# A change to a kernel

A Trainium2 kernel in raw Bass. Each change is traced through the code before it is run; then its result is given, and at the end why.

## The inputs

The reference program's inputs, by name, type and shape:

~~~text
L0_attn_x: float32 [4, 2048, 256]
L0_attn_Wq: float32 [256, 256]
L0_attn_bq: float32 [256]
L0_attn_Wk: float32 [256, 256]
L0_attn_bk: float32 [256]
L0_attn_Wv: float32 [256, 256]
L0_attn_bv: float32 [256]
L0_attn_Wo: float32 [256, 256]
L0_attn_bo: float32 [256]
L0_ffn_w_gate: float32 [704, 256]
L0_ffn_w_up: float32 [704, 256]
L0_ffn_w_down: float32 [256, 704]
~~~

## The kernel

This version passes the check below. Parts that the changes do not touch are left out, as marked.

~~~python
from contextlib import ExitStack
import concourse.bass as bass
from concourse import mybir
ALU = mybir.AluOpType
ACT = mybir.ActivationFunctionType
AX = mybir.AxisListType
F32 = mybir.dt.float32
F32R = mybir.dt.float32r
BF16 = mybir.dt.bfloat16
U32 = mybir.dt.uint32
P = 128
B, N, D = 4, 2048, 256
HEADS, DH = 16, 16
BLK = 64
DC = D // P
FF = 704
FC = -(-FF // P)
FL = FF - (FC - 1) * P
QB = 16
SCALE = DH ** -0.5
# ... lines 21 to 30 left out
MAGIC = 1.5 * 2.0 ** 22
EXPONENT = 0x7F800000
SHORT = 1.0 - 2.0 ** -22
class Tile:
    def __init__(self, pair, c):
        self.n = pair * 2 + c
        self.half = pair + c // 2
        self.odd = c % 2
def wait(eng, sem, count):
    if not isinstance(count, int) or count > 0:
        eng.wait_ge(sem, count)
def wait_from(eng, sem, t, back, per, k):
    if not isinstance(t.n, int) or t.n >= back:
        eng.wait_ge(sem, (t.n - back) * per + k)
def run_steps(eng, steps, lag, step):
    fill = lag + lag % 2 + 2
    for s in range(fill):
        step(lambda k, s=s: Tile(0, s - k) if s >= k else None)
    with eng.Fori(fill // 2, steps // 2) as pair:
        for c in range(2):
            step(lambda k, c=c: Tile(pair, c - k))
    for s in range(steps, steps + lag):
        step(lambda k, s=s: Tile(0, s - k) if s - k < steps else None)
def each_of_block(a):
    return a.rearrange("p (b o) -> p b o", o=1).broadcast_to([a.shape[0], a.shape[1], QB])
# ... lines 56 to 60 left out
def project(nc, x, wq, bq, wk, bk, wv, bv, parts, v_scr):
    TOK = 512
    TILES = B * N // TOK
    PER = N // TOK
    SUB = TOK // P
    QK = 2 * DC
    with ExitStack() as ctx:
        sb = lambda n, s, d: ctx.enter_context(nc.sbuf_tensor("pr_" + n, s, d))
        ps = lambda n, s, d: ctx.enter_context(nc.psum_tensor("pr_" + n, s, d))
        sem = lambda n: ctx.enter_context(nc.semaphore("pr_" + n))
        ident = sb("ident", [P, P], F32)
# ... lines 72 to 74 left out
        bias = sb("bias", [P, QK], F32)
        bvb = sb("bvb", [P, D], F32)
        x_in = sb("x_in", [P, 2, SUB, D], F32)
        xT_hi = sb("xT_hi", [P, 2, DC, TOK], F32R)
        xT_lo = sb("xT_lo", [P, 2, DC, TOK], F32R)
        part = [sb(f"part{i}", [P, 2, QK, TOK], BF16) for i in range(3)]
        rest = sb("rest", [P, QK, TOK], F32)
        v_out = sb("v_out", [P, 2, SUB, D], F32)
        xT_ps = ps("xT_ps", [P, DC, TOK], F32)
# ... lines 84 to 88 left out
        x_loaded = [sem(f"x_loaded{i}") for i in range(2)]
        xT_done, xT_hi_done, xT_lo_done = sem("xT_done"), sem("xT_hi_done"), sem("xT_lo_done")
# ... lines 91 to 94 left out
        stored = [sem(f"stored{i}") for i in range(2)]
# ... lines 96 to 108 left out
            def step(at):
                if t := at(0):
                    wait(sp, xT_done, t.n - 1)
                    sp.dma_start(x_in[:, t.odd], x_t[t.n]).then_inc(x_loaded[t.odd], 16)
                if t := at(2):
                    b, tt = t.n // PER, t.n % PER
                    sp.wait_ge(part0_done, t.n * QK + QK)
                    sp.wait_ge(part1_done, t.n * QK + QK)
                    sp.wait_ge(part2_done, t.n * QK + QK)
                    for i in range(3):
                        for c in range(QK):
                            sp.dma_start(parts[i, c // DC, b, c % DC, :, bass.ts(tt, TOK)],
                                         part[i][:, t.odd, c]).then_inc(stored[t.odd], 16)
                    sp.wait_ge(v_added, t.n + 1)
                    for s in range(SUB):
                        sp.dma_start(v_scr[b, :, bass.ds(tt * TOK + s * P, P), :].rearrange("g p r -> p g r"),
                                     v_out[:, t.odd, s].rearrange("p (g r) -> p g r", g=HG)
                                     ).then_inc(stored[t.odd], 16)
# ... lines 127 to 132 left out
            def step(at):
                if t := at(1):
                    wait(pool, stored[t.odd], t.half * 16 * STORES)
                    for c in range(QK):
                        pool.wait_ge(part1_done, t.n * QK + c + 1)
                        pool.tensor_tensor(part[2][:, t.odd, c], rest[:, c], part[1][:, t.odd, c],
                                           ALU.subtract).then_inc(part2_done, 1)
# ... lines 140 to 177 left out
            def step(at):
                if t := at(0):
                    act.wait_ge(xT_done, t.n + 1)
                    wait(act, v_done, t.n - 1)
                    act.copy(xT_hi[:, t.odd], xT_ps[:]).then_inc(xT_hi_done, 1)
                if t := at(1):
                    wait(act, stored[t.odd], t.half * 16 * STORES)
                    for c in range(QK):
                        act.wait_ge(qk_done, t.n * QK + c + 1)
                        act.activation(part[0][:, t.odd, c], qk_ps[:, c], ACT.Identity,
                                       bias=bias[:, c:c + 1]).then_inc(part0_done, 1)
                    for c in range(QK):
                        act.wait_ge(rest_done, t.n * QK + c + 1)
                        act.copy(part[1][:, t.odd, c], rest[:, c]).then_inc(part1_done, 1)
# ... lines 192 to 199 left out
            def step(at):
                if t := at(0):
                    dve.wait_ge(xT_hi_done, t.n + 1)
                    dve.tensor_tensor(xT_lo[:, t.odd], xT_ps[:], xT_hi[:, t.odd].bitcast(F32),
                                      ALU.subtract).then_inc(xT_lo_done, 1)
                if t := at(1):
                    for c in range(QK):
                        dve.wait_ge(part0_done, t.n * QK + c + 1)
                        wait(dve, part2_done, t.n * QK + c + 1 - QK)
                        dve.scalar_tensor_tensor(rest[:, c], qk_ps[:, c], bias[:, c:c + 1],
                                                 part[0][:, t.odd, c], ALU.add, ALU.subtract
                                                 ).then_inc(rest_done, 1)
                    dve.wait_ge(v_done, t.n + 1)
                    wait(dve, stored[t.odd], t.half * 16 * STORES)
                    dve.tensor_tensor(v_out[:, t.odd], v_ps[:],
                                      bvb[:].rearrange("p (o d) -> p o d", o=1).broadcast_to([P, SUB, D]),
                                      ALU.add).then_inc(v_added, 1)
            run_steps(dve, TILES, 1, step)
def attend(nc, parts, v_scr, attn_scr):
    AU, BU, CH = 10 * GH, 5 * GH, 4
    CP = PAIRS // CH
    WIN = 3 * BLK
    VC = DH + 1
# ... lines 223 to 232 left out
    with ExitStack() as ctx:
        sb = lambda n, s, d: ctx.enter_context(nc.sbuf_tensor("at_" + n, s, d))
        ps = lambda n, s, d: ctx.enter_context(nc.psum_tensor("at_" + n, s, d))
        sem = lambda n: ctx.enter_context(nc.semaphore("at_" + n))
        ident = sb("ident", [P, P], F32)
# ... lines 238 to 260 left out
        ident_ready, preset = sem("ident_ready"), sem("preset")
# ... lines 262 to 275 left out
        PRESETS, BUF_PRESETS = 5, 8
# ... lines 277 to 392 left out
                    clear(tiles[:, :, 0:BLK], "low")
# ... lines 394 to 402 left out
        def _(pe):
# ... lines 404 to 433 left out
            def exp_unit(g, buf, u):
# ... lines 435 to 441 left out
                if c < 0:
                    for t in range(1, PAIRS + 1):
                        last = pe.matmul(out[:, (t - 1) * BLK:t * BLK], k[:, t * P:(t + 1) * P],
                                         q[:, 0:BLK], start=True, stop=True)
                else:
                    for off, col, first, n in TILES_OF_CHUNK:
                        t, query = c * CP + off, c * CP * P + first
                        last = pe.matmul(out[:, col:col + n], k[:, t * P:(t + 1) * P],
                                         q[:, query:query + n], start=True, stop=True)
                last.then_inc(exp_full, 1)
            def values(g, buf, c, first, until):
# ... lines 453 to 467 left out
                for n in range(first, until):
                    v, t, pr, src, dst = terms[n]
                    for j in range(GH):
                        last = pe.matmul(o_ps[32 * j:32 * j + VC, dst], v[:, t, j], pr[:, j, src],
# ... lines 472 to 474 left out
            def turn_values(g, c, has_next):
# ... lines 476 to 479 left out
                for i in range(CP):
                    last = pe.transpose(t_ps[:, i * P:(i + 1) * P], oT[c % 2][:, i * P:(i + 1) * P], ident[:])
# ... lines 482 to 517 left out
        def _(act):
            def exponentiate(g, u):
# ... lines 520 to 523 left out
                if c < 0:
                    act.activation(prob0[:, j], exp_ps[u % 2][:], ACT.Exp,
                                   scale=SCALE).then_inc(exp_done, 1)
                else:
                    act.activation(prob[c % 2][:, j], exp_ps[u % 2][:], ACT.Exp,
                                   scale=SCALE).then_inc(exp_done, 1)
# ... lines 530 to 547 left out
        def _(dve):
# ... lines 549 to 564 left out
            def split_maxima(g):
# ... lines 566 to 580 left out
                dve.scalar_tensor_tensor(m0_lo[M:M + GH], m0[M:M + GH], -1.0, m0_hi[M:M + GH],
                                         ALU.mult, ALU.subtract).then_inc(m_split, 1)
            def normalise(g, c):
                dve.wait_ge(oT_done, g * CH + c + 1)
                heads = t_ps[:].rearrange("p (t j r) -> p t j r", t=CP, j=GH)
                dve.reciprocal(rsum[:], heads[:, :, :, DH]).then_inc(normed, 1)
                dve.wait_ge(normed, (g * CH + c) * 2 + 1)
                wait(dve, attn_out[c], g * 16)
                dve.tensor_tensor(attn[:, c].rearrange("p t (j d) -> p t j d", j=GH), heads[:, :, :, 0:DH],
                                  rsum[:].rearrange("p t (j o) -> p t j o", o=1).broadcast_to([P, CP, GH, DH]),
                                  ALU.mult).then_inc(normed, 1)
# ... lines 592 to 603 left out
                            normalise(g if c < 2 else g - 1, c)
            groups(dve, body)
            normalise(GROUPS - 1, 2)
            normalise(GROUPS - 1, 3)
def finish(nc, x, wo, bo, w_gate, w_up, w_down, attn_scr, out):
    TILES = B * N // P
# ... lines 610 to 616 stand in the diff
        sem = lambda n: ctx.enter_context(nc.semaphore("fi_" + n))
        ident = sb("ident", [P, P], F32)
        eps = sb("eps", [P, 1], F32)
        half = sb("half", [P, 1], F32)
# ... lines 621 to 626 stand in the diff
        with ExitStack() as wctx:
            wsb = lambda n, s, d: wctx.enter_context(nc.sbuf_tensor("wt_" + n, s, d))
# ... lines 629 to 634 stand in the diff
            tr_ps = [wctx.enter_context(nc.psum_tensor(f"wt_tr_ps{i}", [P, 512], F32)) for i in range(4)]
            ready, loaded, zeroed = wsem("ident_ready"), wsem("loaded"), wsem("zeroed")
            wo_hi_done, wo_lo_done = wsem("wo_hi_done"), wsem("wo_lo_done")
            quant, scaled, turned, hi_done, lo_done = (wsem("quant"), wsem("scaled"), wsem("turned"), wsem("hi_done"), wsem("lo_done"))
            WQ = 8
            wblock = wctx.enter_context(nc.Block())
            turns = []
            for src, hi, lo in ((0, wg_hi, wg_lo), (1, wu_hi, wu_lo)):
                for c in range(DC):
                    for r in range(FC):
                        rows = P if r < FC - 1 else FL
                        turns.append((src, r * D + c * P, P, rows, hi[:, c, r * P:r * P + rows],
                                      lo[:, c, r * P:r * P + rows]))
            for r in range(FC):
                for c in range(DC):
                    cols = P if r < FC - 1 else FL
                    turns.append((2, c * FF + r * P, cols, P, wd_hi[0:cols, r, c * P:(c + 1) * P],
                                  wd_lo[0:cols, r, c * P:(c + 1) * P]))
            @wblock.sync
            def _(sp):
                sp.wait_ge(zeroed, 2)
                for i, w in enumerate((w_gate, w_up)):
                    sp.dma_start(raw[i][:, 0:(FC - 1) * D].rearrange("p (r d) -> p r d", d=D),
                                 w[0:(FC - 1) * P].rearrange("(r p) d -> p r d", p=P)).then_inc(loaded, 16)
                    sp.dma_start(raw[i][0:FL, (FC - 1) * D:], w[(FC - 1) * P:]).then_inc(loaded, 16)
# ... lines 660 to 662 left out
                sp.dma_start(bob[:], bo.rearrange("(o d) -> o d", o=1).broadcast_to([P, D])).then_inc(loaded, 16)
            @wblock.gpsimd
            def _(pool):
                for i in range(2):
                    pool.memset(raw[i][FL:P, (FC - 1) * D:], 0.0).then_inc(zeroed, 1)
                pool.wait_ge(zeroed, 2)
                pool.memset(half[:], -0.5).then_inc(zeroed, 1)
# ... lines 670 to 675 stand in the diff
                dve.wait_ge(loaded, 16 * 7)
                for w in range(3):
                    cols = GW if w < 2 else DW
                    nb = cols // QB
                    base = w * WQ
                    blocks = lambda a: a[:, 0:cols].rearrange("p (b q) -> p b q", q=QB)
                    wide = each_of_block
                    neg, rec = sm[:, 0, 0:nb], sm[:, 1, 0:nb]
                    if w:
                        dve.wait_ge(scaled, w)
                    dve.tensor_reduce(neg, blocks(raw[w]), AX.X, ALU.max,
                                      apply_absolute_value=True).then_inc(quant, 1)
                    dve.wait_ge(quant, base + 1)
                    dve.tensor_scalar(neg, neg, -1.0 / 6.0, -1e-12, ALU.mult, ALU.min).then_inc(quant, 1)
                    dve.wait_ge(quant, base + 2)
                    dve.reciprocal(rec, neg).then_inc(quant, 1)
                    dve.wait_ge(quant, base + 3)
                    dve.scalar_tensor_tensor(blocks(xn), blocks(raw[w]), -SHORT, wide(rec),
                                             ALU.mult, ALU.mult).then_inc(quant, 1)
                    dve.wait_ge(quant, base + 4)
                    dve.tensor_scalar(pw[:, 0:cols].bitcast(U32), xn[:, 0:cols].bitcast(U32), EXPONENT,
                                      None, ALU.bitwise_and).then_inc(quant, 1)
                    dve.wait_ge(quant, base + 5)
                    dve.tensor_scalar(pw[:, 0:cols], pw[:, 0:cols], 1.0, MAGIC, ALU.max,
                                      ALU.mult).then_inc(quant, 1)
                    dve.wait_ge(quant, base + 6)
                    dve.tensor_tensor(xn[:, 0:cols], xn[:, 0:cols], pw[:, 0:cols], ALU.add).then_inc(quant, 1)
                    dve.wait_ge(quant, base + 7)
                    dve.tensor_tensor(xn[:, 0:cols], pw[:, 0:cols], xn[:, 0:cols],
# ... lines 705 to 711 stand in the diff
                    dve.wait_ge(hi_done, n + 1)
                    dve.tensor_tensor(lo, tr_ps[n % 4][0:m, 0:rows], hi.bitcast(F32),
                                      ALU.subtract).then_inc(lo_done, 1)
            @wblock.scalar
# ... lines 716 to 721 stand in the diff
            @wblock.tensor
            def _(pe):
                pe.wait_ge(ready, 2)
                pe.wait_ge(scaled, 3)
                for n, (src, col, m, rows, hi, lo) in enumerate(turns):
                    if n >= 4:
                        pe.wait_ge(lo_done, n - 3)
# ... lines 729 to 1036 stand in the diff
    attn_scr = nc.dram_tensor("attn_scr", [B, HG, N, GROWS], F32, kind="Internal").ap()
    project(nc, x, wq, bq, wk, bk, wv, bv, parts, v_scr)
    attend(nc, parts, v_scr, attn_scr)
    finish(nc, x, wo, bo, w_gate, w_up, w_down, attn_scr, out)
_INS = ['L0_attn_x', 'L0_attn_Wq', 'L0_attn_bq', 'L0_attn_Wk', 'L0_attn_bk', 'L0_attn_Wv', 'L0_attn_bv',
        'L0_attn_Wo', 'L0_attn_bo', 'L0_ffn_w_gate', 'L0_ffn_w_up', 'L0_ffn_w_down']
def kernel(**inputs):
# ... lines 1044 to 1053 left out
    out = nc.dram_tensor("out_dram", (B, N, D), _mybir.dt.float32, kind="ExternalOutput").ap()
# ... lines 1055 to 1057 left out
~~~

## The check

Each version is built for the chip and then run in the instruction-level simulator with its race detector on. The run must end, and the outputs must be finite and agree with the reference within bounds. A version can fail by a data race, a semaphore race, a deadlock, NaN or inf, wrong values, a read of memory that it has not written, or a refusal by the build. The simulator fills memory that was never written with NaN and refuses most reads of bytes that still belong to an earlier tile.

## Change 1, to the kernel above

~~~diff
--- before.py
+++ after.py
@@ -610,7 +610,7 @@
     XB, HB = D // QB, FF // QB
     NA = 512
     NB = FF - NA
-    LN, LN2, QX, QH = 4, 4, 7, 9
+    LN, QX, QH = 3, 5, 7
     with ExitStack() as ctx:
         sb = lambda n, s, d: ctx.enter_context(nc.sbuf_tensor("fi_" + n, s, d))
         ps = lambda n, s, d: ctx.enter_context(nc.psum_tensor("fi_" + n, s, d))
@@ -621,6 +621,7 @@
         wo_raw = sb("wo_raw", [P, DC, D], F32)
         wo_hi, wo_lo = sb("wo_hi", [P, DC, D], F32R), sb("wo_lo", [P, DC, D], F32R)
         bob = sb("bob", [P, D], F32)
+        bo_hi, bo_hl, spread = sb("bo_hi", [P, D], F32R), sb("bo_hl", [P, D], F32R), sb("spread", [P, P], F32R)
         wg_hi, wg_lo = sb("wg_hi", [P, DC, FF], F32R), sb("wg_lo", [P, DC, FF], F32R)
         wu_hi, wu_lo = sb("wu_hi", [P, DC, FF], F32R), sb("wu_lo", [P, DC, FF], F32R)
         wd_hi, wd_lo = sb("wd_hi", [P, FC, D], F32R), sb("wd_lo", [P, FC, D], F32R)
@@ -629,6 +630,7 @@
             wsem = lambda n: wctx.enter_context(nc.semaphore("wt_" + n))
             GW = FC * D
             DW = DC * FF
+            part = wsb("part", [P, 1], F32)
             raw = [wsb("raw_g", [P, GW], F32), wsb("raw_u", [P, GW], F32), wsb("raw_d", [P, DW], F32)]
             xn, pw, sm = wsb("xn", [P, GW], F32), wsb("pw", [P, GW], F32), wsb("sm", [P, 2, GW // QB], F32)
             wq4 = [wsb("q4_g", [P, GW], F32), wsb("q4_u", [P, GW], F32), wsb("q4_d", [P, DW], F32)]
@@ -670,6 +672,8 @@
                 pool.wait_ge(zeroed, 3)
                 pool.memset(eps[:], EPS).then_inc(zeroed, 1)
                 pool.wait_ge(zeroed, 4)
+                pool.memset(part[:], 2.0 / P).then_inc(zeroed, 1)
+                pool.wait_ge(zeroed, 5)
                 make_identity(pool, ident, ready)
             @wblock.vector
             def _(dve):
@@ -705,7 +709,11 @@
                                       ALU.subtract).then_inc(quant, 1)
                     dve.wait_ge(quant, base + 8)
                     dve.tensor_tensor(blocks(wq4[w]), blocks(xn), wide(neg), ALU.mult).then_inc(scaled, 1)
-                dve.wait_ge(wo_hi_done, 1)
+                dve.memset(wd_hi[FL:P, FC - 1].bitcast(F32), 0.0)
+                dve.memset(wd_lo[FL:P, FC - 1].bitcast(F32), 0.0)
+                dve.wait_ge(wo_hi_done, 4)
+                dve.tensor_tensor(bo_hl[P // 2:], bob[P // 2:], bo_hi[P // 2:].bitcast(F32),
+                                  ALU.subtract).then_inc(wo_lo_done, 1)
                 dve.tensor_tensor(wo_lo[:], wo_raw[:], wo_hi[:].bitcast(F32),
                                   ALU.subtract).then_inc(wo_lo_done, 1)
                 for n, (src, col, m, rows, hi, lo) in enumerate(turns):
@@ -716,6 +724,10 @@
             def _(act):
                 act.wait_ge(loaded, 16 * 7)
                 act.copy(wo_hi[:], wo_raw[:]).then_inc(wo_hi_done, 1)
+                act.copy(bo_hi[:], bob[:]).then_inc(wo_hi_done, 1)
+                act.copy(bo_hl[0:P // 2], bob[0:P // 2]).then_inc(wo_hi_done, 1)
+                act.wait_ge(zeroed, 5)
+                act.activation(spread[:], part[:].broadcast_to([P, P]), ACT.Copy).then_inc(wo_hi_done, 1)
                 for n, (src, col, m, rows, hi, lo) in enumerate(turns):
                     act.wait_ge(turned, n + 1)
                     act.copy(hi, tr_ps[n % 4][0:m, 0:rows]).then_inc(hi_done, 1)
@@ -729,308 +741,300 @@
                     pe.transpose(tr_ps[n % 4][0:m, 0:P], wq4[src][:, col:col + m], ident[:]).then_inc(turned, 1)
         a_in = sb("a_in", [P, 2, D], F32)
         x_in = sb("x_in", [P, 2, D], F32)
-        xb = sb("xb", [P, 2, D], F32)
-        aT_hi, aT_lo = sb("aT_hi", [P, 2, DC, P], F32R), sb("aT_lo", [P, 2, DC, P], F32R)
+        ax_hi, ax_lo = sb("ax_hi", [P, 2, 2 * DC, P], F32R), sb("ax_lo", [P, 2, 2 * DC, P], F32R)
         res1 = sb("res1", [P, 2, D], F32)
         stats = sb("stats", [P, 2, 2, 8], F32)
-        rstd = sb("rstd", [P, 2, 2, 1], F32)
-        x1 = sb("x1", [P, 6, D], F32)
+        rstd = sb("rstd", [P, 2, 2, 3], F32)
+        x1 = sb("x1", [P, 2, D], F32)
+        x1_kept = sb("x1_kept", [P, TILES, D], F32)
         x_small = sb("x_small", [P, 2, 2, XB], F32)
-        xn, xp, xr = sb("xn", [P, 2, D], F32), sb("xp", [P, 2, D], F32), sb("xr", [P, 2, D], F32)
+        xn, xp, xm = sb("xn", [P, 2, D], F32), sb("xp", [P, 2, D], F32), sb("xm", [P, 2, D], F32)
         xq = sb("xq", [P, 2, D], F32)
-        xT_hi, xT_lo = sb("xT_hi", [P, 2, DC, P], F32R), sb("xT_lo", [P, 2, DC, P], F32R)
         silu = sb("silu", [P, 2, FF], F32)
         h = sb("h", [P, 2, FF], F32)
         h_small = sb("h_small", [P, 2, 2, HB], F32)
-        hn, hp, hr = sb("hn", [P, 2, FF], F32), sb("hp", [P, 2, FF], F32), sb("hr", [P, 2, FF], F32)
-        hq = sb("hq", [P, 2, FF], F32)
+        hn, hp, hm = sb("hn", [P, 2, FF], F32), sb("hp", [P, 2, FF], F32), sb("hm", [P, 2, FF], F32)
+        hq = sb("hq", [P, 2, FC * P], F32)
         hT_hi, hT_lo = sb("hT_hi", [P, 2, FC, P], F32R), sb("hT_lo", [P, 2, FC, P], F32R)
         res2 = sb("res2", [P, 2, D], F32)
         y_out = sb("y_out", [P, 2, D], F32)
-        magic_bias = sb("magic_bias", [P, 1], F32)
-        aT_ps = ps("aT_ps", [P, 512], F32)
-        xT_ps = ps("xT_ps", [P, 512], F32)
-        pr_ps = ps("pr_ps", [P, 512], F32)
+        magic = sb("magic", [P, 2], F32)
+        ax_ps = ps("ax_ps", [P, 2 * DC, P], F32)
+        wo_ps, down_ps = ps("wo_ps", [P, D], F32), ps("down_ps", [P, D], F32)
         g_ps, u_ps, gu_ps = ps("g_ps", [P, NA], F32), ps("u_ps", [P, NA], F32), ps("gu_ps", [P, 512], F32)
         hT_ps = ps("hT_ps", [P, 1024], F32)
-        aT = lambda c: aT_ps[:, c * P:(c + 1) * P]
-        magic_set = sem("magic_set")
+        hT_view = hT_ps[:, 0:FC * P].rearrange("p (c n) -> p c n", n=P)
+        preset = sem("preset")
         a_loaded = [sem(f"a_loaded{i}") for i in range(2)]
         x_loaded = [sem(f"x_loaded{i}") for i in range(2)]
-        xb_done = sem("xb_done")
-        aT_done, aT_hi_done, aT_lo_done = sem("aT_done"), sem("aT_hi_done"), sem("aT_lo_done")
-        wo_done, ln1 = sem("wo_done"), sem("ln1")
-        rstd1, rstd2 = sem("rstd1"), sem("rstd2")
-        quant_x, floor_x, xq_done = sem("quant_x"), sem("floor_x"), sem("xq_done")
-        xT_done, xT_hi_done, xT_lo_done = sem("xT_done"), sem("xT_hi_done"), sem("xT_lo_done")
+        kept = [sem(f"kept{i}") for i in range(2)]
+        axT_done, ax_hi_done, ax_lo_done = sem("axT_done"), sem("ax_hi_done"), sem("ax_lo_done")
+        wo_done, ln1, ln2 = sem("wo_done"), sem("ln1"), sem("ln2")
+        less1, less2 = sem("less1"), sem("less2")
+        rstd1, rstd2, x1_done, y_done = sem("rstd1"), sem("rstd2"), sem("x1_done"), sem("y_done")
+        quant_x, magic_x, grid_x, xq_done = sem("quant_x"), sem("magic_x"), sem("grid_x"), sem("xq_done")
         gate_up_done, silu_done = sem("gate_up_done"), sem("silu_done")
-        quant_h, floor_h, hq_done = sem("quant_h"), sem("floor_h"), sem("hq_done")
+        quant_h, magic_h, grid_h, hq_done = sem("quant_h"), sem("magic_h"), sem("grid_h"), sem("hq_done")
         hT_done, hT_hi_done, hT_lo_done = sem("hT_done"), sem("hT_hi_done"), sem("hT_lo_done")
-        down_done, ln2 = sem("down_done"), sem("ln2")
+        down_done = sem("down_done")
         stored = [sem(f"stored{i}") for i in range(2)]
+        PRESETS = 3
         block = ctx.enter_context(nc.Block())
-        PER = N // P
         x_t = x.rearrange("b (t p) d -> (b t) p d", p=P)
         out_t = out.rearrange("b (t p) d -> (b t) p d", p=P)
         a_t = attn_scr.rearrange("b g (t p) r -> b t p g r", p=P)
-        LAG = 5
-        x1_of = lambda t: x1[:, t.six]
-        def run6(eng, step):
-            class T6:
-                def __init__(self, six_i, c):
-                    self.n = six_i * 6 + c
-                    self.half = six_i * 3 + c // 2
-                    self.odd = c % 2
-                    self.six = c % 6
-            last6 = TILES // 6
-            for s in range(12):
-                step(lambda k, s=s: T6(0, s - k) if s >= k else None)
-            with eng.Fori(2, last6) as i:
-                for c in range(6):
-                    step(lambda k, c=c: T6(i, c - k))
-            for s in range(last6 * 6, TILES + LAG):
-                step(lambda k, s=s: T6(0, s - k) if s - k < TILES else None)
+        PER = N // P
+        LAG, XK = 11, 5
+        def transposed(at):
+            ta, tx = at(0), at(XK)
+            if ta:
+                return ta.n, ta.odd, slice(0, 2 * DC if tx else DC)
+            return (tx.n + XK, (tx.odd + XK) % 2, slice(DC, 2 * DC)) if tx else (None, None, None)
         @block.sync
         def _(sp):
             def step(at):
                 if t := at(0):
-                    wait(sp, aT_done, t.n - 1)
+                    wait(sp, axT_done, t.n - 1)
+                    wait_from(sp, ln1, t, 2, LN, 1)
                     sp.dma_start(a_in[:, t.odd].rearrange("p (g r) -> p g r", g=HG),
                                  a_t[t.n // PER, t.n % PER]).then_inc(a_loaded[t.odd], 16)
-                    wait(sp, xb_done, t.n - 1)
                     sp.dma_start(x_in[:, t.odd], x_t[t.n]).then_inc(x_loaded[t.odd], 16)
-                if t := at(5):
-                    sp.wait_ge(ln2, t.n * LN2 + 4)
+                if t := at(3):
+                    sp.wait_ge(x1_done, t.n + 1)
+                    sp.dma_start(x1_kept[:, t.n], x1[:, t.odd]).then_inc(kept[t.odd], 16)
+                if t := at(LAG + 1):
+                    sp.wait_ge(y_done, t.n + 1)
                     sp.dma_start(out_t[t.n], y_out[:, t.odd]).then_inc(stored[t.odd], 16)
-            run6(sp, step)
+            run_steps(sp, TILES, LAG + 1, step)
             for i in range(2):
                 sp.wait_ge(stored[i], 16 * TILES // 2)
         @block.tensor
         def _(pe):
-            def three(out_, left, right, first, last, kc=None):
+            def three(dst, left, right, first, last_):
                 (lh, ll), (rh, rl) = left, right
-                pe.matmul(out_, lh, rh, start=first, stop=False)
-                pe.matmul(out_, ll, rh, start=False, stop=False)
-                return pe.matmul(out_, lh, rl, start=False, stop=last)
+                pe.matmul(dst, lh, rh, start=first, stop=False)
+                pe.matmul(dst, ll, rh, start=False, stop=False)
+                return pe.matmul(dst, lh, rl, start=False, stop=last_)
+            pe.wait_ge(preset, PRESETS)
             def step(at):
-                if t := at(1):
-                    pe.wait_ge(aT_lo_done, t.n + 1)
-                    wait_from(pe, ln2, t, 5, LN2, 1)
-                    for c in range(DC):
-                        last = three(pr_ps[:, 0:D], (aT_hi[:, t.odd, c], aT_lo[:, t.odd, c]),
-                                     (wo_hi[:, c], wo_lo[:, c]), c == 0, c == DC - 1)
-                    last.then_inc(wo_done, 1)
+                n, odd, chunks = transposed(at)
+                if n is not None:
+                    wait(pe, ax_lo_done, n)
                 if t := at(0):
                     pe.wait_ge(a_loaded[t.odd], t.half * 16 + 16)
-                    wait(pe, aT_lo_done, t.n)
                     for c in range(DC):
-                        last = pe.transpose(aT(c), a_in[:, t.odd, c * P:(c + 1) * P], ident[:])
-                    last.then_inc(aT_done, 1)
-                if t := at(2):
+                        last = pe.transpose(ax_ps[:, c], a_in[:, t.odd, c * P:(c + 1) * P], ident[:])
+                if t := at(XK):
                     pe.wait_ge(xq_done, t.n + 1)
-                    wait(pe, xT_lo_done, t.n)
                     for c in range(DC):
-                        last = pe.transpose(xT_ps[:, c * P:(c + 1) * P], xq[:, t.odd, c * P:(c + 1) * P],
-                                            ident[:])
-                    last.then_inc(xT_done, 1)
-                if t := at(4):
+                        last = pe.transpose(ax_ps[:, DC + c], xq[:, t.odd, c * P:(c + 1) * P], ident[:])
+                if n is not None:
+                    last.then_inc(axT_done, 1)
+                if t := at(9):
                     pe.wait_ge(hq_done, t.n + 1)
-                    wait(pe, hT_lo_done, 2 * t.n)
+                    wait(pe, hT_lo_done, t.n)
                     for c in range(FC):
-                        rows = P if c < FC - 1 else FL
-                        last = pe.transpose(hT_ps[0:rows, c * P:(c + 1) * P],
-                                            hq[:, t.odd, c * P:c * P + rows], ident[:])
+                        last = pe.transpose(hT_view[:, c], hq[:, t.odd, c * P:(c + 1) * P], ident[:])
                     last.then_inc(hT_done, 1)
-                if t := at(5):
-                    pe.wait_ge(hT_lo_done, 2 * t.n + 2)
-                    if (t1 := at(1)) is not None:
-                        pe.wait_ge(ln1, t1.n * LN + 1)
-                    else:
-                        pe.wait_ge(ln1, (TILES - 1) * LN + 1)
-                        wait(pe, ln2, (t.n - 1) * LN2 + 1)
+                if t := at(1):
+                    pe.wait_ge(ax_lo_done, t.n + 1)
+                    wait_from(pe, ln1, t, 1, LN, 1)
+                    pe.matmul(wo_ps[:], spread[:], bo_hl[:], start=True, stop=False)
+                    for c in range(DC):
+                        last = three(wo_ps[:], (ax_hi[:, t.odd, c], ax_lo[:, t.odd, c]),
+                                     (wo_hi[:, c], wo_lo[:, c]), False, c == DC - 1)
+                    last.then_inc(wo_done, 1)
+                if t := at(10):
+                    pe.wait_ge(hT_lo_done, t.n + 1)
+                    wait_from(pe, ln2, t, 1, LN, 1)
                     for c in range(FC):
-                        rows = P if c < FC - 1 else FL
-                        last = three(pr_ps[:, 0:D], (hT_hi[0:rows, t.odd, c], hT_lo[0:rows, t.odd, c]),
-                                     (wd_hi[0:rows, c], wd_lo[0:rows, c]), c == 0, c == FC - 1)
+                        last = three(down_ps[:], (hT_hi[:, t.odd, c], hT_lo[:, t.odd, c]),
+                                     (wd_hi[:, c], wd_lo[:, c]), c == 0, c == FC - 1)
                     last.then_inc(down_done, 1)
-                if t := at(3):
-                    pe.wait_ge(xT_lo_done, t.n + 1)
+                if t := at(6):
+                    odd = (t.odd + XK) % 2
+                    pe.wait_ge(ax_lo_done, t.n + XK + 1)
                     wait_from(pe, quant_h, t, 1, QH, 2)
                     for dst, hi, lo, cols in ((g_ps[:], wg_hi, wg_lo, slice(0, NA)),
                                               (u_ps[:], wu_hi, wu_lo, slice(0, NA)),
                                               (gu_ps[:, 0:NB], wg_hi, wg_lo, slice(NA, FF)),
                                               (gu_ps[:, NB:2 * NB], wu_hi, wu_lo, slice(NA, FF))):
                         for c in range(DC):
-                            last = three(dst, (xT_hi[:, t.odd, c], xT_lo[:, t.odd, c]),
+                            last = three(dst, (ax_hi[:, odd, DC + c], ax_lo[:, odd, DC + c]),
                                          (hi[:, c, cols], lo[:, c, cols]), c == 0, c == DC - 1)
                         last.then_inc(gate_up_done, 1)
-            run6(pe, step)
+            run_steps(pe, TILES, LAG, step)
         @block.scalar
         def _(act):
-            act.wait_ge(magic_set, 1)
+            act.wait_ge(preset, PRESETS)
+            def less_mean(which, t, ln, less):
+                act.wait_ge(ln, t.n * LN + 3)
+                act.activation(rstd[:, which, t.odd, 1:2], stats[:, which, t.odd, 6:7], ACT.Copy,
+                               scale=-1.0).then_inc(less, 1)
+            def normalised(dst, src, which, t, rs, done):
+                act.wait_ge(rs, 3 * t.n + 3)
+                act.activation(dst, src, ACT.Identity, scale=rstd[:, which, t.odd, 0:1],
+                               bias=rstd[:, which, t.odd, 2:3]).then_inc(done, 1)
+            def magics(t, p_, m_, quant, per, count, used):
+                act.wait_ge(quant, t.n * per + per)
+                wait(act, used, t.n - 1)
+                act.activation(m_[:, t.odd], p_[:, t.odd], ACT.Relu, bias=magic[:, 0:1],
+                               scale=MAGIC).then_inc(count, 1)
+                act.wait_ge(count, 2 * t.n + 1)
+                act.activation(m_[:, t.odd], m_[:, t.odd], ACT.Identity, bias=magic[:, 1:2]).then_inc(count, 1)
             def step(at):
-                if t := at(0):
-                    act.wait_ge(aT_done, t.n + 1)
-                    wait(act, wo_done, t.n - 1)
-                    act.copy(aT_hi[:, t.odd], aT_ps[:, 0:D].rearrange("p (c n) -> p c n", c=DC)
-                             ).then_inc(aT_hi_done, 1)
                 if t := at(2):
-                    act.wait_ge(xT_done, t.n + 1)
-                    wait(act, gate_up_done, 4 * (t.n - 1))
-                    act.copy(xT_hi[:, t.odd], xT_ps[:, 0:D].rearrange("p (c n) -> p c n", c=DC)
-                             ).then_inc(xT_hi_done, 1)
-                if t := at(4):
-                    act.wait_ge(hT_done, t.n + 1)
-                    wait(act, down_done, t.n - 1)
-                    act.copy(hT_hi[:, t.odd, 0:FC - 1],
-                             hT_ps[:, 0:(FC - 1) * P].rearrange("p (c n) -> p c n", n=P)
-                             ).then_inc(hT_hi_done, 1)
-                    act.copy(hT_hi[0:FL, t.odd, FC - 1], hT_ps[0:FL, (FC - 1) * P:FC * P]
-                             ).then_inc(hT_hi_done, 1)
-                if t := at(3):
+                    less_mean(0, t, ln1, less1)
+                if t := at(11):
+                    less_mean(1, t, ln2, less2)
+                if t := at(7):
                     act.wait_ge(gate_up_done, 4 * t.n + 1)
                     wait_from(act, quant_h, t, 2, QH, 2)
                     act.activation(silu[:, t.odd, 0:NA], g_ps[:], ACT.Silu).then_inc(silu_done, 1)
                     act.wait_ge(gate_up_done, 4 * t.n + 4)
                     act.activation(silu[:, t.odd, NA:FF], gu_ps[:, 0:NB], ACT.Silu).then_inc(silu_done, 1)
-                if t := at(1):
-                    act.wait_ge(quant_x, t.n * QX + 5)
-                    act.activation(xr[:, t.odd], xp[:, t.odd], ACT.Relu, bias=magic_bias[:], scale=MAGIC
-                                   ).then_inc(floor_x, 1)
+                n, odd, chunks = transposed(at)
+                if n is not None:
+                    act.wait_ge(axT_done, n + 1)
+                    if at(0):
+                        wait(act, wo_done, n - 1)
+                    elif at(2):
+                        act.wait_ge(wo_done, TILES)
+                    if at(XK):
+                        wait(act, gate_up_done, 4 * (n - XK - 1))
+                    act.copy(ax_hi[:, odd, chunks], ax_ps[:, chunks]).then_inc(ax_hi_done, 1)
+                if t := at(9):
+                    act.wait_ge(hT_done, t.n + 1)
+                    wait(act, down_done, t.n - 1)
+                    act.copy(hT_hi[:, t.odd], hT_view).then_inc(hT_hi_done, 1)
+                if t := at(2):
+                    wait(act, kept[t.odd], t.half * 16)
+                    wait_from(act, quant_x, t, 2, QX, 4)
+                    normalised(x1[:, t.odd], res1[:, t.odd], 0, t, rstd1, x1_done)
+                if t := at(11):
+                    wait(act, stored[t.odd], t.half * 16)
+                    normalised(y_out[:, t.odd], res2[:, t.odd], 1, t, rstd2, y_done)
                 if t := at(3):
-                    act.wait_ge(quant_h, t.n * QH + 7)
-                    act.activation(hr[:, t.odd], hp[:, t.odd], ACT.Relu, bias=magic_bias[:], scale=MAGIC
-                                   ).then_inc(floor_h, 1)
-            run6(act, step)
+                    magics(t, xp, xm, quant_x, QX, magic_x, xq_done)
+                if t := at(7):
+                    magics(t, hp, hm, quant_h, QH, magic_h, hq_done)
+            run_steps(act, TILES, LAG, step)
         @block.gpsimd
         def _(pool):
-            pool.memset(magic_bias[:], -MAGIC).then_inc(magic_set, 1)
-            def inverse_root(variance, which, t, ln, sem_):
+            pool.memset(magic[:, 0:1], -MAGIC).then_inc(preset, 1)
+            pool.memset(magic[:, 1:2], MAGIC).then_inc(preset, 1)
+            pool.memset(hq[:, :, FF:], 0.0).then_inc(preset, 1)
+            pool.wait_ge(preset, PRESETS)
+            def inverse_root(which, t, ln, less, count):
+                root, times = rstd[:, which, t.odd, 0:1], rstd[:, which, t.odd, 2:3]
                 pool.wait_ge(ln, t.n * LN + 3)
-                pool.tensor_tensor(rstd[:, which, t.odd], variance, eps[:], ALU.add).then_inc(sem_, 1)
-                pool.wait_ge(sem_, 2 * t.n + 1)
-                pool.tensor_tensor(rstd[:, which, t.odd], rstd[:, which, t.odd], half[:],
-                                   ALU.pow).then_inc(sem_, 1)
+                pool.tensor_tensor(root, stats[:, which, t.odd, 7:8], eps[:], ALU.add).then_inc(count, 1)
+                pool.wait_ge(count, 3 * t.n + 1)
+                pool.tensor_tensor(root, root, half[:], ALU.pow).then_inc(count, 1)
+                pool.wait_ge(less, t.n + 1)
+                pool.wait_ge(count, 3 * t.n + 2)
+                pool.tensor_tensor(times, root, rstd[:, which, t.odd, 1:2], ALU.mult).then_inc(count, 1)
+            def to_grid(t, n_, m_, q_, small, magic_done, count, later, turned, done):
+                n, m = n_[:, t.odd], m_[:, t.odd]
+                blocks = lambda a: a.rearrange("p (b q) -> p b q", q=QB)
+                pool.wait_ge(magic_done, 2 * t.n + 2)
+                pool.tensor_tensor(n, m, n, ALU.add).then_inc(count, 1)
+                pool.wait_ge(count, 2 * t.n + 1)
+                pool.tensor_tensor(n, m, n, ALU.subtract).then_inc(count, 1)
+                wait_from(pool, turned, t, 2, 1, later + 1)
+                pool.wait_ge(count, 2 * t.n + 2)
+                pool.tensor_tensor(blocks(q_), blocks(n), each_of_block(small[:, t.odd, 0]),
+                                   ALU.mult).then_inc(done, 1)
             def step(at):
-                if t := at(1):
-                    inverse_root(stats[:, 0, t.odd, 7:8], 0, t, ln1, rstd1)
-                if t := at(0):
-                    pool.wait_ge(x_loaded[t.odd], t.half * 16 + 16)
-                    wait_from(pool, ln1, t, 2, LN, 1)
-                    pool.tensor_tensor(xb[:, t.odd], x_in[:, t.odd], bob[:], ALU.add).then_inc(xb_done, 1)
-                if t := at(5):
-                    inverse_root(stats[:, 1, t.odd, 7:8], 1, t, ln2, rstd2)
-                if t := at(1):
-                    pool.wait_ge(quant_x, t.n * QX + 7)
-                    wait(pool, xT_done, t.n - 1)
-                    pool.tensor_tensor(xq[:, t.odd].rearrange("p (b q) -> p b q", q=QB),
-                                       xn[:, t.odd].rearrange("p (b q) -> p b q", q=QB),
-                                       each_of_block(x_small[:, t.odd, 0]),
-                                       ALU.mult).then_inc(xq_done, 1)
-                if t := at(3):
-                    pool.wait_ge(quant_h, t.n * QH + 9)
-                    wait(pool, hT_done, t.n - 1)
-                    pool.tensor_tensor(hq[:, t.odd].rearrange("p (b q) -> p b q", q=QB),
-                                       hn[:, t.odd].rearrange("p (b q) -> p b q", q=QB),
-                                       each_of_block(h_small[:, t.odd, 0]),
-                                       ALU.mult).then_inc(hq_done, 1)
-            run6(pool, step)
+                if t := at(2):
+                    inverse_root(0, t, ln1, less1, rstd1)
+                if t := at(11):
+                    inverse_root(1, t, ln2, less2, rstd2)
+                if t := at(4):
+                    to_grid(t, xn, xm, xq[:, t.odd], x_small, magic_x, grid_x, XK, axT_done, xq_done)
+                if t := at(8):
+                    to_grid(t, hn, hm, hq[:, t.odd, 0:FF], h_small, magic_h, grid_h, 0, hT_done, hq_done)
+            run_steps(pool, TILES, LAG, step)
         @block.vector
         def _(dve):
             blocks = lambda a: a.rearrange("p (b q) -> p b q", q=QB)
-            wide = each_of_block
-            def moments(which, t, total, left, right, count, per):
-                st = stats[:, which, t.odd]
-                dve.tensor_tensor(total, left, right, ALU.add).then_inc(count, 1)
-                dve.wait_ge(count, t.n * per + 1)
-                dve.bn_stats(st[:, 0:6], total).then_inc(count, 1)
-            def aggregate(which, t, count):
-                st = stats[:, which, t.odd]
-                dve.bn_aggr(st[:, 6:8], st[:, 0:6]).then_inc(count, 1)
-            def scales(small, src, count, base):
-                neg, rec = small[:, 0], small[:, 1]
-                dve.tensor_reduce(neg, blocks(src), AX.X, ALU.max, apply_absolute_value=True
+            def low(dst, turned, hi, hi_done, n, done):
+                dve.wait_ge(hi_done, n + 1)
+                dve.tensor_tensor(dst, turned, hi.bitcast(F32), ALU.subtract).then_inc(done, 1)
+            def reduce_blocks(small, src, count):
+                dve.tensor_reduce(small[:, 0], blocks(src), AX.X, ALU.max, apply_absolute_value=True
+                                  ).then_inc(count, 1)
+            def minus_scales(small, count, base):
+                dve.wait_ge(count, base)
+                dve.tensor_scalar(small[:, 0], small[:, 0], -1.0 / 6.0, -1e-12, ALU.mult, ALU.min
                                   ).then_inc(count, 1)
                 dve.wait_ge(count, base + 1)
-                dve.tensor_scalar(neg, neg, -1.0 / 6.0, -1e-12, ALU.mult, ALU.min).then_inc(count, 1)
-                dve.wait_ge(count, base + 2)
-                dve.reciprocal(rec, neg).then_inc(count, 1)
-                dve.wait_ge(count, base + 3)
-            def quotient(n_, p_, src, small, count, base):
-                dve.scalar_tensor_tensor(blocks(n_), blocks(src), -SHORT, wide(small[:, 1]),
+                dve.reciprocal(small[:, 1], small[:, 0]).then_inc(count, 1)
+            def quotient(n_, src, small, count, base):
+                dve.wait_ge(count, base)
+                dve.scalar_tensor_tensor(blocks(n_), blocks(src), -SHORT, each_of_block(small[:, 1]),
                                          ALU.mult, ALU.mult).then_inc(count, 1)
-                dve.wait_ge(count, base + 1)
+            def power(n_, p_, count, base):
+                dve.wait_ge(count, base)
                 dve.tensor_scalar(p_.bitcast(U32), n_.bitcast(U32), EXPONENT, None,
                                   ALU.bitwise_and).then_inc(count, 1)
-            def to_grid(n_, p_, r_, count, base):
-                dve.scalar_tensor_tensor(p_, r_, MAGIC, n_, ALU.add, ALU.add).then_inc(count, 1)
-                dve.wait_ge(count, base + 1)
-                dve.scalar_tensor_tensor(n_, r_, MAGIC, p_, ALU.add, ALU.subtract).then_inc(count, 1)
             def step(at):
-                if t := at(1):
-                    dve.wait_ge(wo_done, t.n + 1)
-                    dve.wait_ge(xb_done, t.n + 1)
-                    moments(0, t, res1[:, t.odd], pr_ps[:, 0:D], xb[:, t.odd], ln1, LN)
-                    dve.wait_ge(ln1, t.n * LN + 2)
-                if t := at(0):
-                    dve.wait_ge(aT_hi_done, t.n + 1)
-                    dve.tensor_tensor(aT_lo[:, t.odd], aT_ps[:, 0:D].rearrange("p (c n) -> p c n", c=DC),
-                                      aT_hi[:, t.odd].bitcast(F32), ALU.subtract).then_inc(aT_lo_done, 1)
-                if t := at(1):
-                    aggregate(0, t, ln1)
-                if t := at(2):
-                    dve.wait_ge(xT_hi_done, t.n + 1)
-                    dve.tensor_tensor(xT_lo[:, t.odd], xT_ps[:, 0:D].rearrange("p (c n) -> p c n", c=DC),
-                                      xT_hi[:, t.odd].bitcast(F32), ALU.subtract).then_inc(xT_lo_done, 1)
-                if t := at(4):
-                    dve.wait_ge(hT_hi_done, 2 * t.n + 2)
-                    dve.tensor_tensor(hT_lo[:, t.odd, 0:FC - 1],
-                                      hT_ps[:, 0:(FC - 1) * P].rearrange("p (c n) -> p c n", n=P),
-                                      hT_hi[:, t.odd, 0:FC - 1].bitcast(F32), ALU.subtract
-                                      ).then_inc(hT_lo_done, 1)
-                    dve.tensor_tensor(hT_lo[0:FL, t.odd, FC - 1], hT_ps[0:FL, (FC - 1) * P:FC * P],
-                                      hT_hi[0:FL, t.odd, FC - 1].bitcast(F32), ALU.subtract
-                                      ).then_inc(hT_lo_done, 1)
-                if t := at(1):
-                    dve.wait_ge(rstd1, 2 * t.n + 2)
-                    dve.tensor_scalar(x1_of(t), res1[:, t.odd], stats[:, 0, t.odd, 6:7],
-                                      rstd[:, 0, t.odd, 0:1], ALU.subtract, ALU.mult).then_inc(ln1, 1)
-                    dve.wait_ge(ln1, t.n * LN + 4)
+                if t := at(3):
+                    dve.wait_ge(x1_done, t.n + 1)
                     wait(dve, xq_done, t.n - 1)
-                    scales(x_small[:, t.odd], x1_of(t), quant_x, t.n * QX)
-                    quotient(xn[:, t.odd], xp[:, t.odd], x1_of(t), x_small[:, t.odd], quant_x, t.n * QX + 3)
-                if t := at(5):
-                    dve.wait_ge(down_done, t.n + 1)
-                    moments(1, t, res2[:, t.odd], pr_ps[:, 0:D], x1_of(t), ln2, LN2)
-                    dve.wait_ge(ln2, t.n * LN2 + 2)
-                if t := at(3):
+                    reduce_blocks(x_small[:, t.odd], x1[:, t.odd], quant_x)
+                    minus_scales(x_small[:, t.odd], quant_x, t.n * QX + 1)
+                    quotient(xn[:, t.odd], x1[:, t.odd], x_small[:, t.odd], quant_x, t.n * QX + 3)
+                if t := at(7):
+                    dve.wait_ge(gate_up_done, 4 * t.n + 4)
                     dve.wait_ge(silu_done, 2 * t.n + 1)
-                    dve.wait_ge(gate_up_done, 4 * t.n + 4)
-                    wait(dve, hq_done, t.n - 1)
                     dve.tensor_tensor(h[:, t.odd, 0:NA], silu[:, t.odd, 0:NA], u_ps[:],
                                       ALU.mult).then_inc(quant_h, 1)
-                if t := at(5):
-                    aggregate(1, t, ln2)
                 if t := at(3):
+                    wait(dve, magic_x, 2 * (t.n - 1))
+                    power(xn[:, t.odd], xp[:, t.odd], quant_x, t.n * QX + 4)
+                if t := at(7):
                     dve.wait_ge(silu_done, 2 * t.n + 2)
                     dve.tensor_tensor(h[:, t.odd, NA:FF], silu[:, t.odd, NA:FF], gu_ps[:, NB:2 * NB],
                                       ALU.mult).then_inc(quant_h, 1)
+                n, odd, chunks = transposed(at)
+                if n is not None:
+                    low(ax_lo[:, odd, chunks], ax_ps[:, chunks], ax_hi[:, odd, chunks], ax_hi_done, n, ax_lo_done)
+                if t := at(7):
                     dve.wait_ge(quant_h, t.n * QH + 2)
-                    scales(h_small[:, t.odd], h[:, t.odd], quant_h, t.n * QH + 2)
-                    quotient(hn[:, t.odd], hp[:, t.odd], h[:, t.odd], h_small[:, t.odd],
-                             quant_h, t.n * QH + 5)
+                    wait(dve, hq_done, t.n - 1)
+                    reduce_blocks(h_small[:, t.odd], h[:, t.odd], quant_h)
+                    minus_scales(h_small[:, t.odd], quant_h, t.n * QH + 3)
+                    quotient(hn[:, t.odd], h[:, t.odd], h_small[:, t.odd], quant_h, t.n * QH + 5)
                 if t := at(1):
-                    dve.wait_ge(floor_x, t.n + 1)
-                    to_grid(xn[:, t.odd], xp[:, t.odd], xr[:, t.odd], quant_x, t.n * QX + 5)
-                if t := at(5):
-                    dve.wait_ge(rstd2, 2 * t.n + 2)
-                    wait(dve, stored[t.odd], t.half * 16)
-                    dve.tensor_scalar(y_out[:, t.odd], res2[:, t.odd], stats[:, 1, t.odd, 6:7],
-                                      rstd[:, 1, t.odd, 0:1], ALU.subtract, ALU.mult).then_inc(ln2, 1)
-                if t := at(3):
-                    dve.wait_ge(floor_h, t.n + 1)
-                    to_grid(hn[:, t.odd], hp[:, t.odd], hr[:, t.odd], quant_h, t.n * QH + 7)
-            run6(dve, step)
+                    dve.wait_ge(wo_done, t.n + 1)
+                    dve.wait_ge(x_loaded[t.odd], t.half * 16 + 16)
+                    wait(dve, x1_done, t.n - 1)
+                    dve.tensor_tensor(res1[:, t.odd], wo_ps[:], x_in[:, t.odd], ALU.add).then_inc(ln1, 1)
+                if t := at(7):
+                    wait(dve, magic_h, 2 * (t.n - 1))
+                    power(hn[:, t.odd], hp[:, t.odd], quant_h, t.n * QH + 6)
+                if t := at(1):
+                    dve.wait_ge(ln1, t.n * LN + 1)
+                    dve.bn_stats(stats[:, 0, t.odd, 0:6], res1[:, t.odd]).then_inc(ln1, 1)
+                if t := at(10):
+                    dve.wait_ge(down_done, t.n + 1)
+                    dve.wait_ge(kept[t.odd], t.half * 16 + 16)
+                    wait(dve, y_done, t.n - 1)
+                    dve.tensor_tensor(res2[:, t.odd], down_ps[:], x1_kept[:, t.n], ALU.add).then_inc(ln2, 1)
+                    dve.wait_ge(ln2, t.n * LN + 1)
+                    dve.bn_stats(stats[:, 1, t.odd, 0:6], res2[:, t.odd]).then_inc(ln2, 1)
+                if t := at(1):
+                    dve.wait_ge(ln1, t.n * LN + 2)
+                if t := at(10):
+                    dve.wait_ge(ln2, t.n * LN + 2)
+                if t := at(9):
+                    low(hT_lo[:, t.odd], hT_view, hT_hi[:, t.odd], hT_hi_done, t.n, hT_lo_done)
+                if t := at(1):
+                    dve.bn_aggr(stats[:, 0, t.odd, 6:8], stats[:, 0, t.odd, 0:6]).then_inc(ln1, 1)
+                if t := at(10):
+                    dve.bn_aggr(stats[:, 1, t.odd, 6:8], stats[:, 1, t.odd, 0:6]).then_inc(ln2, 1)
+            run_steps(dve, TILES, LAG, step)
 def layer(nc, x, wq, bq, wk, bk, wv, bv, wo, bo, w_gate, w_up, w_down, out):
     parts = nc.dram_tensor("parts", [3, 2, B, DC, P, N], BF16, kind="Internal").ap()
     v_scr = nc.dram_tensor("v_scr", [B, HG, N, GROWS], F32, kind="Internal").ap()
~~~

### Trace

1. Hunks in order.
 - Constants: `LN2` goes; `LN, QX, QH` become 3, 5, 7.
 - New weight-phase buffers: `bo_hi`, `bo_hl`, `spread` (F32R) and `part`.
 - Pool: `part` memset, `zeroed` reaches 5.
 - DVE: zeroes `wd_hi`/`wd_lo[FL:P, FC-1]`, waits `wo_hi_done` 4, writes `bo_hl[64:]`.
 - ACT: three more writes on `wo_hi_done`.
 - Main phase: `ax_hi/ax_lo/ax_ps` merge the two transposes. `x1_kept` keeps all 64 tiles. `xm/hm` replace `xr/hr`, `hq` widens to 768, and PSUM `pr_ps` splits into `wo_ps` and `down_ps`. `run6` gives way to `run_steps` with LAG 11.
 - All five engine programs are rewritten.

2. Weight phase. Pool's `zeroed` counts run 2, 3, 4, 5 (`part` last). ACT waits `zeroed, 5` before `spread`. `wo_hi_done` then totals 4: `wo_hi`, `bo_hi`, `bo_hl[0:64]`, `spread`. DVE waits 4 before reading `bo_hi`, so no cycle appears, since Pool waits for neither engine. Partition slices start at 0 or 64. FL = 704-640 = 64, and the turns write `wd_hi[0:64, 5]`, so the memset of 64..127 is disjoint. The memsets carry no increment, but their first reader is in the later Block, as for the last `wo_lo` and `wd_lo` writes.

3. Is the bias right? `spread` holds 2/128 = 1/64 everywhere. The product is (64·hi + 64·lo)/64, that is hi + lo of `bob`. It opens the group with `start=True, stop=False`, and `three(..., False, ...)` accumulates onto it. The value agrees with the bias in the old `xb`.

4. Space. Persistent buffers take 45,064 bytes; the main buffers about 141,944, with `x1_kept` at 65,536. The total is near 187,000 of about 212,900 bytes. The `wt_` buffers are released first and come to less. PSUM is ax 1 bank, g, u, gu 3, hT 2, and wo and down at 1 KiB each: at most 8 banks.

5. Loop shape. `fill` = 11+1+2 = 14, so `Fori(7, 32)` covers s = 14..63, and the tail is 64..74. For sync, lag 12 also gives fill 14 and tail to 75, so `at(12)` reaches tile 63. In the loop `(c-k)//2` and `(c-k)%2` keep half and parity right.

6. `transposed`. For s = 0..4 only chunks 0:2 are used; 5..63 all four; 64..68 chunks 2:4 with n = s. One `axT_done` per s. PE waits `ax_lo_done >= s` before rewriting `ax_ps`; DVE's `low` comes after ACT's copy through `ax_hi_done`, so both readers are finished. ACT's slot guards: `wo_done >= n-1` means wo(n-2) is done; `gate_up_done >= 4(n-6)` means tile n-7, the previous X tenant of that parity, is done. Gate for tile s-6 reads parity (s-6+5)%2, the slot written at s-1, behind `ax_lo_done >= t.n+6`. All agree.

7. Loads and the x1 copy. `a_in` waits axT of step n-2; `x_in` waits `ln1 >= 3(n-2)+1`, the add that read it. x1 slot n is rewritten after `kept[odd] >= 16·half` and `quant_x >= 5(n-2)+4`, the quotient, which is x1's last DVE reader. Thus no two DMAs are in flight on one `kept` semaphore, the hazard the Trainium skill's DMA page warns of. `x1_kept[:, t.n]` is read after `kept >= 16·half+16`, seven steps after its issue. `y_out` waits `stored`.

8. Normalisation. DVE increments `ln1` three times: add, bn_stats, bn_aggr, each waiting for the one before. Pool's `rstd1` runs 3n+1 (add), 3n+2 (pow), 3n+3 (times), with `less` awaited before `times`. ACT waits 3n+3. Could stats or rstd of n overwrite those of n-2? The res1 add waits `x1_done >= n-1`, which implies rstd1 3(n-2)+3 and both earlier stats readers; Pool's and ACT's writes follow that through ln1. For the second norm, `y_done >= n-1` does the same.

9. Quantisation. `quant_x`: reduce 1, scalar 2, reciprocal 3, quotient 4, power 5. The waits base+1, +2, +3, +4 match. `quant_h`: two products, reduce 3, 4, 5, 6, power 7; its waits 2, 3, 4, 5, 6 match and ACT waits 7. A DVE read after write is not safe by program order (the Trainium skill's Vector page), but each link has its wait. `xp/hp` reuse waits `magic >= 2(n-1)`; `xn`, small and `xm` reuse wait `xq_done`/`hq_done >= n-1`. Pool's `xq` waits axT >= (n-2)+6, the step n+3 that transposed tile n-2.

10. Values. ACT forms relu(MAGIC·p - MAGIC) + MAGIC = MAGIC·max(p,1), exact for the small powers of two here. Pool forms m+n, then m-(m+n), the same negated rounding as before, with a wait between the Pool instructions. x1 becomes res1·r + (-mean·r), equal but for rounding.

11. Unwritten reads. `hq[:, :, 704:768]` is zeroed by Pool, and PE waits `preset, 3`. So transpose chunk 5 gives zero rows 64..127 of hT, met by zeroed `wd` rows. The copies of `hT_view` are full width. No NaN source remains. GpSimd touches no PSUM.

12. Deadlock. Take step s in the middle. PE: transposes need xq(s-5), hq(s-9), both Pool step s-1; wo needs ln1(s-2); gate(s-6) last needs h2(s-7) of DVE step s. DVE reaches h2 after silu(s-7), which ACT issues before its copies and which needs only gate(s-7) from PE step s-1. ACT's ax copy needs PE's transposes, earlier in step s than gate. ACT's x1(s-2) needs Pool's root, fed by `less` and ln1 of step s-1. `magics` h needs DVE's power h, behind res1, behind wo(s-1), which precedes gate. Sync needs only ACT step s-1. Tail s = 64: ACT waits `wo_done, 64`, and PE issues wo(63) at step 64 after `ax_lo_done >= 64`. No cycle.

13. PSUM separation. PE may write down(s-10) while DVE reads `wo_ps` for s-1; the waits order only each tensor's own accesses. Do `wo_ps` and `down_ps`, 1 KiB each, lie in one bank? Older tensors were declared 512 wide. Per the Trainium skill's PSUM page, one shared bank would collide. The printed lines do not show where the allocator places them; with a bank each the count is exactly 8. This stays open. In `ax_ps`, `hT_ps`, `gu_ps`, the engines take turns by semaphores.

14. Weighing. No certain fault was found. The riskiest new access is the split `wo_ps`/`down_ps` pair, safe if banks are separate; next is `x1_kept[:, t.n]`, closed by `dve.wait_ge(kept[t.odd], t.half * 16 + 16)`. A pass is forecast, with a bank conflict as the chief alternative.

Verdict before the run: it passes the check (chance of passing: 73 in 100).

### Result

The version passed the check.

## Why change 1 passed

A near version failed with a data race:

~~~text
PsumBankConflict: PSUM bank conflict (core 0): Activation READ(fi_ax_ps) and the earlier PE WRITE(fi_ax_ps) both use PSUM bank 0, partitions 0-31, and nothing orders them: the earlier instruction is PE instruction #8222 and engine Activation is only synchronized with PE instructions through #8220.
Prior Instruction I-8777 :  PE Matmult out=[dt.float32@fi_ax_ps_set+384:[[512, 128], [1, 128]]] in=[dt.float32@fi_ident_set:[[128, 128], [1, 128]], dt.float32@fi_xq_set+128:[[512, 128], [1, 128]]] start_tensor_calc=True stop_tensor_calc=True is_transpose=True tile_size=(128, 128) tile_position=(0, 0)  update:S[fi_xT_done]++1
[cut]
~~~

From that version to this one (the hunks that bear on the fault; 10 others are left out):

~~~diff
--- before.py
+++ after.py
@@ -771,10 +769,9 @@
         x_loaded = [sem(f"x_loaded{i}") for i in range(2)]
         kept = [sem(f"kept{i}") for i in range(2)]
-        aT_done, aT_hi_done, aT_lo_done = sem("aT_done"), sem("aT_hi_done"), sem("aT_lo_done")
+        axT_done, ax_hi_done, ax_lo_done = sem("axT_done"), sem("ax_hi_done"), sem("ax_lo_done")
         wo_done, ln1, ln2 = sem("wo_done"), sem("ln1"), sem("ln2")
         less1, less2 = sem("less1"), sem("less2")
         rstd1, rstd2, x1_done, y_done = sem("rstd1"), sem("rstd2"), sem("x1_done"), sem("y_done")
         quant_x, magic_x, grid_x, xq_done = sem("quant_x"), sem("magic_x"), sem("grid_x"), sem("xq_done")
-        xT_done, xT_hi_done, xT_lo_done = sem("xT_done"), sem("xT_hi_done"), sem("xT_lo_done")
         gate_up_done, silu_done = sem("gate_up_done"), sem("silu_done")
         quant_h, magic_h, grid_h, hq_done = sem("quant_h"), sem("magic_h"), sem("grid_h"), sem("hq_done")
@@ -788,10 +785,15 @@
         a_t = attn_scr.rearrange("b g (t p) r -> b t p g r", p=P)
         PER = N // P
-        LAG = 11
+        LAG, XK = 11, 5
+        def transposed(at):
+            ta, tx = at(0), at(XK)
+            if ta:
+                return ta.n, ta.odd, slice(0, 2 * DC if tx else DC)
+            return (tx.n + XK, (tx.odd + XK) % 2, slice(DC, 2 * DC)) if tx else (None, None, None)
         @block.sync
         def _(sp):
             def step(at):
                 if t := at(0):
-                    wait(sp, aT_done, t.n - 1)
+                    wait(sp, axT_done, t.n - 1)
                     wait_from(sp, ln1, t, 2, LN, 1)
                     sp.dma_start(a_in[:, t.odd].rearrange("p (g r) -> p g r", g=HG),
@@ -816,16 +818,17 @@
             pe.wait_ge(preset, PRESETS)
             def step(at):
+                n, odd, chunks = transposed(at)
+                if n is not None:
+                    wait(pe, ax_lo_done, n)
                 if t := at(0):
                     pe.wait_ge(a_loaded[t.odd], t.half * 16 + 16)
-                    wait(pe, aT_lo_done, t.n)
                     for c in range(DC):
-                        last = pe.transpose(aT_ps[:, c], a_in[:, t.odd, c * P:(c + 1) * P], ident[:])
-                    last.then_inc(aT_done, 1)
-                if t := at(5):
+                        last = pe.transpose(ax_ps[:, c], a_in[:, t.odd, c * P:(c + 1) * P], ident[:])
+                if t := at(XK):
                     pe.wait_ge(xq_done, t.n + 1)
-                    wait(pe, xT_lo_done, t.n)
                     for c in range(DC):
-                        last = pe.transpose(xT_ps[:, c], xq[:, t.odd, c * P:(c + 1) * P], ident[:])
-                    last.then_inc(xT_done, 1)
+                        last = pe.transpose(ax_ps[:, DC + c], xq[:, t.odd, c * P:(c + 1) * P], ident[:])
+                if n is not None:
+                    last.then_inc(axT_done, 1)
                 if t := at(9):
                     pe.wait_ge(hq_done, t.n + 1)
@@ -890,12 +894,14 @@
                     act.wait_ge(gate_up_done, 4 * t.n + 4)
                     act.activation(silu[:, t.odd, NA:FF], gu_ps[:, 0:NB], ACT.Silu).then_inc(silu_done, 1)
-                if t := at(0):
-                    act.wait_ge(aT_done, t.n + 1)
-                    wait(act, wo_done, t.n - 1)
-                    act.copy(aT_hi[:, t.odd], aT_ps).then_inc(aT_hi_done, 1)
-                if t := at(5):
-                    act.wait_ge(xT_done, t.n + 1)
-                    wait(act, gate_up_done, 4 * (t.n - 1))
-                    act.copy(xT_hi[:, t.odd], xT_ps).then_inc(xT_hi_done, 1)
+                n, odd, chunks = transposed(at)
+                if n is not None:
+                    act.wait_ge(axT_done, n + 1)
+                    if at(0):
+                        wait(act, wo_done, n - 1)
+                    elif at(2):
+                        act.wait_ge(wo_done, TILES)
+                    if at(XK):
+                        wait(act, gate_up_done, 4 * (n - XK - 1))
+                    act.copy(ax_hi[:, odd, chunks], ax_ps[:, chunks]).then_inc(ax_hi_done, 1)
                 if t := at(9):
                     act.wait_ge(hT_done, t.n + 1)
@@ -992,13 +998,11 @@
                     dve.tensor_tensor(h[:, t.odd, NA:FF], silu[:, t.odd, NA:FF], gu_ps[:, NB:2 * NB],
                                       ALU.mult).then_inc(quant_h, 1)
-                if t := at(0):
-                    low(aT_lo, aT_ps, aT_hi, aT_hi_done, t, aT_lo_done)
+                n, odd, chunks = transposed(at)
+                if n is not None:
+                    low(ax_lo[:, odd, chunks], ax_ps[:, chunks], ax_hi[:, odd, chunks], ax_hi_done, n, ax_lo_done)
                 if t := at(7):
                     dve.wait_ge(quant_h, t.n * QH + 2)
                     wait(dve, hq_done, t.n - 1)
                     reduce_blocks(h_small[:, t.odd], h[:, t.odd], quant_h)
-                if t := at(5):
-                    low(xT_lo, xT_ps, xT_hi, xT_hi_done, t, xT_lo_done)
-                if t := at(7):
                     minus_scales(h_small[:, t.odd], quant_h, t.n * QH + 3)
                     quotient(hn[:, t.odd], h[:, t.odd], h_small[:, t.odd], quant_h, t.n * QH + 5)
~~~

The likeliest break is `ax_ps`: [128, 4, 128] in F32 is 2 KiB per partition, one bank, holding both the attention and the `xq` transposes. The Trainium skill's PSUM page says that two engines may not use one bank and quadrant at once, even in disjoint columns.

The near version counted the halves apart, with `aT_done`/`aT_lo_done` and `xT_done`/`xT_lo_done`. The message names PE writing `fi_ax_ps` at +384, the second `xq` transpose, with `xT_done`. It is #8222, and Activation was ordered only through #8220, likely the last attention transpose. The Activation read is likely the `aT_hi` copy, which, besides `wo_done` for an earlier tile, waited only for `aT_done`; the instruction text is cut.

In this version `wait(pe, ax_lo_done, n)` precedes both transpose groups. `last.then_inc(axT_done, 1)` follows both, ACT waits `act.wait_ge(axT_done, n + 1)`, and DVE's `low` waits `ax_hi_done` and increments `ax_lo_done`. PE, ACT and DVE therefore take the bank in turn, once per step. The simulator's pass does not itself show chip behaviour, but this ordering meets the page's rule.

The trace in hindsight. The forecast was right. Step 6 decided it: one `axT_done` per step, and PE waiting "`ax_lo_done >= s`" before rewriting. Step 13 only asserts that the engines "take turns".

Step 12 has two false claims, both harmless. Silu "needs only gate(s-7)": the code also has `wait_from(act, quant_h, t, 2, QH, 2)`, for tile s-9, from DVE step s-2. "Sync needs only ACT step s-1": its load also waits `axT_done` at s-1 (PE step s-2) and `ln1` for tile s-2's add (DVE step s-1). Its "`less` and ln1 of step s-1" is loose too: only `ln1` comes from step s-1, while `less1` for tile s-2 comes from the start of ACT's own step s, which closes no cycle.

Step 13's doubt about `wo_ps` and `down_ps` sharing a bank rested on unseen placement; the checker's pass reports no conflict, so separate banks are likely.

To carry over. When two transposes are merged into one PSUM bank, check that every writer and reader of either half is ordered against the other half, as one count per step does here, because separate counts per half, with no waits across them, leave the bank shared without order.
